# A change to a kernel

A Trainium2 kernel in raw Bass. Each change is traced through the code before it is run; then its result is given, and at the end why.

## The inputs

From the reference program:

~~~python
kernel_name = 'mk_decoder_preln_d2_seqx_r4_66af73'
~~~

The reference program's inputs, by name, type and shape:

~~~text
x: float32 [4, 512, 256]
ctx_1024: float32 [4, 512, 256]
L0_attn_W_attn: float32 [768, 256]
L0_attn_b_attn: float32 [768]
L0_attn_W_proj: float32 [256, 256]
L0_attn_b_proj: float32 [256]
L0_ffn_router_w: float32 [8, 256]
L0_ffn_experts_bias: float32 [8]
L0_ffn_w1: float32 [8, 256, 512]
L0_ffn_w3: float32 [8, 256, 512]
L0_ffn_w2: float32 [8, 512, 256]
L0_ffn_sw1: float32 [1, 256, 512]
L0_ffn_sw3: float32 [1, 256, 512]
L0_ffn_sw2: float32 [1, 512, 256]
L1_attn_W_qkv: float32 [768, 256]
L1_attn_b_qkv: float32 [768]
L1_attn_W_out: float32 [256, 256]
L1_attn_b_out: float32 [256]
L1_xattn_Wq: float32 [256, 256]
L1_xattn_bq: float32 [256]
L1_xattn_Wkv: float32 [256, 512]
L1_xattn_bkv: float32 [512]
L1_xattn_Wo: float32 [256, 256]
L1_xattn_bo: float32 [256]
L1_ffn_gate_w: float32 [8, 256]
L1_ffn_w1: float32 [8, 1024, 256]
L1_ffn_w2: float32 [8, 256, 1024]
L1_ffn_w3: float32 [8, 1024, 256]
~~~

## The kernel

This version passes the check below. Parts that the changes do not touch are left out, as marked.

~~~python
from contextlib import ExitStack
import numpy as np
import concourse.bass as bass
from concourse import mybir
F32 = mybir.dt.float32
F32R = mybir.dt.float32r
BF16 = mybir.dt.bfloat16
I32 = mybir.dt.int32
U32 = mybir.dt.uint32
ALU = mybir.AluOpType
ACT = mybir.ActivationFunctionType
AX = mybir.AxisListType
P = 128
B, T, D = 4, 512, 256
NT = T // P
CC = D // P
H, HD = 16, 16
# ... lines 18 to 23 left out
class Steps:
    def __init__(self, sem, per):
        self.sem, self.per = sem, per
    def begin(self, eng):
        eng.sem_inc(self.sem, self.per)
    def count(self, b, step):
        return (b + 1) * self.per + step + 1
    def wait(self, eng, b, step):
        eng.wait_ge(self.sem, self.count(b, step))
def wait_all(eng, *waits):
    values = [s.count(b, step) for s, b, step in waits]
    for v in values:
        eng.compute_val(v)
    for (s, _, _), v in zip(waits, values):
        eng.wait_ge(s.sem, v)
# ... lines 39 to 42 left out
def attention_slot(b, g, nxt, prev, kind):
    cross = kind == "cross"
    last = (b, g - 1) if g else (prev, NG - 1)
    maxima = (b, g + 2) if g < 2 else (nxt, g - 2)
    rows = (b, g + 1) if g < 3 else (nxt, 0)
# ... lines 48 to 53 left out
        if nxt is not None and j in rests:
# ... lines 55 to 85 left out
        if nxt is not None and j in preps:
# ... lines 87 to 121 left out
def run_attention(eng, kind, do):
    def steps(schedule):
        for kind, b, g, j in schedule:
            if kind in do:
                do[kind](b, g, j)
    steps(attention_prologue(kind))
    for b in range(B):
        for g in range(NG):
            steps(attention_slot(b, g, b + 1 if b + 1 < B else None, b - 1 if b else None, kind))
    steps(attention_tail(B - 1, kind))
def attention(nc, tag, x, const, w, kind):
    cross, causal = kind == "cross", kind == "causal"
    with ExitStack() as ctx:
        def sb(name, shape, dt=F32):
            return ctx.enter_context(nc.sbuf_tensor(f"{tag}_sb_{name}", shape, dt))
        def ps(name, shape, dt=F32):
            return ctx.enter_context(nc.psum_tensor(f"{tag}_{name}", shape, dt))
        def sem(name):
            sems.append(nc.alloc_semaphore(name=f"{tag}_{name}"))
            return sems[-1]
        def steps(name, per):
            return Steps(sem(name), per)
        sems = []
        ctx.callback(nc.all_engine_barrier)
        ctx.callback(nc.clear_and_free_semaphores, sems)
# ... lines 147 to 151 left out
        stats = sb("stats", [P, NT, 6])
        mv = sb("mv", [P, NT, 2])
        rstd = sb("rstd", [P, 2, NT])
        xn = sb("xn", [P, NT, D])
        xnT = sb("xnT", [P, CC, T])
# ... lines 157 to 174 left out
        nothing = sb("nothing", [P, 1])
# ... lines 176 to 186 left out
        ln_stats = steps("ln_stats", 2 * NT)
        ln_rstd = steps("ln_rstd", 2)
        xn_done = steps("xn_done", NT)
# ... lines 190 to 216 left out
        TURNS = 8 * NG * each
        turns = [n % 3 for n in range(TURNS)]
# ... lines 219 to 224 left out
        def scores_read(eng, b, turn):
            for n in range(turn - 1, turn - TURNS, -1):
# ... lines 227 to 229 left out
                if n % each == 0:
                    if not isinstance(of, int) or of >= 0:
                        exp_done.wait(eng, of, 8 * slot + j)
                        return
                else:
                    if slot >= 2:
                        of = of + 1
                    if not isinstance(of, int) or 0 <= of < B:
                        a_max.wait(eng, of, 8 * ((slot + 2) % NG) + j)
# ... lines 239 to 241 left out
        def stacks_wait(eng, b, i):
            if isinstance(b, int) and b == 0:
                return
            for g in (2 * (i % 2), 2 * (i % 2) + 1):
                eng.wait_ge((stacked if i < 2 else kstacked)[g], b * STACKED)
# ... lines 247 to 251 left out
        def in_part(part, chunk, p, e):
            at = 32 * (p % 4) + 16 * e
            return part[at:at + 16, chunk, :].bitcast(F32)
        def in_stack(st, p, e, n):
            at = 64 * e + 16 * n
# ... lines 257 to 259 left out
        def _(sp):
# ... lines 261 to 263 left out
            sp.dma_start(bv[:, :], w["bv"] if cross else w["bv"].to_broadcast([P, D])).then_inc(w_in, 16)
            sp.dma_start(bo[:, :], w["bo"].to_broadcast([P, D])).then_inc(w_in, 16)
            def context_in(b, *_):
# ... lines 267 to 269 left out
            def stack(b, g, _):
                hg = g // 2
                wait_all(sp, (hi_done, b, hg), (lo_done, b, hg), (s_ready, b - 1, 8 * g + 7))
                for p in (2 * g, 2 * g + 1):
                    for e in range(2):
                        for n, part in enumerate((hi, lo, hi)):
                            sp.dma_start(in_stack(qst, p, e, n), in_part(part, hg, p, e)).then_inc(stacked[g], 16)
            def rows(b, g, _):
                row_read.wait(sp, b, g)
# ... lines 279 to 285 stand in the diff
            k_free.begin(pool)
            x_biased.begin(pool)
            if not cross:
                vaug_done.begin(pool)
            def ln(b, *_):
                ln_stats.wait(pool, b, 2 * NT - 1)
                xn_done.wait(pool, b - 1, NT - 1)
                pool.tensor_tensor(rstd[:, 0, :], mv[:, :, 1], const["eps"][:, :], ALU.add).then_inc(ln_rstd.sem, 1)
                ln_rstd.wait(pool, b, 0)
                pool.tensor_tensor(rstd[:, 1, :], rstd[:, 0, :], const["minus_half"][:, :], ALU.pow
                                   ).then_inc(ln_rstd.sem, 1)
# ... lines 297 to 303 left out
            def stack(b, g, _):
# ... lines 305 to 314 left out
            def bias(b, *_):
                if b == 0:
                    pool.wait_ge(w_in, NW * 16)
                xn_done.wait(pool, b, NT - 1)
# ... lines 319 to 333 left out
        def _(dve):
# ... lines 335 to 337 left out
            def ln(b, *_):
                if causal and isinstance(b, int) and b == 1:
                    dve.wait_ge(const["x_in"], 16)
                ln_stats.wait(dve, b - 1, 2 * NT - 1)
                for t in range(NT):
                    dve.bn_stats(stats[:, t, :], x[:, bass.ds(b * NT + t, 1), :]).then_inc(ln_stats.sem, 1)
                ln_stats.wait(dve, b, NT - 1)
                ln_rstd.wait(dve, b - 1, 1)
                xn_done.wait(dve, b - 1, NT - 1)
                dve.memset(nothing[:, :], 0.0)
                for t in range(NT):
                    dve.bn_aggr(mv[:, t, :], stats[:, t, :]).then_inc(ln_stats.sem, 1)
            def normal(b, *_):
                ln_stats.wait(dve, b, 2 * NT - 1)
                ln_rstd.wait(dve, b, 1)
                m_ready.wait(dve, b - 1, 1)
                for t in range(NT):
                    dve.tensor_scalar(xn[:, t, :], x[:, bass.ds(b * NT + t, 1), :], mv[:, t, 0:1],
                                      rstd[:, 1, t:t + 1], ALU.subtract, ALU.mult).then_inc(xn_done.sem, 1)
# ... lines 357 to 389 left out
            def invert(b, g, _):
# ... lines 391 to 393 left out
                dve.reciprocal(rz[:, :, :], by_query[:, :, :, HD]).then_inc(z_read.sem, 1)
# ... lines 395 to 416 left out
            def scale_v(b, g, kt):
# ... lines 418 to 423 left out
                dve.reciprocal(rzsum[:, :, :], zsum[:, n % 4:n % 4 + 2, :]).then_inc(rz_done.sem, 1)
                rz_done.wait(dve, b, w)
                pv_done.wait(dve, b - 1, w)
                at = HD * (g % 2)
                dve.tensor_tensor(vaug[:, kt, GH * g:GH * g + GH, at:at + HD],
# ... lines 429 to 431 left out
                                  ALU.mult).then_inc(vaug_done.sem, 1)
# ... lines 433 to 439 left out
        def _(act):
            for s in (m_act, row_read, hi_done, exp_done, o_copied) + (() if cross else (oT_copied,)):
                s.begin(act)
            def prep(b, use, _):
                m_ready.wait(act, b, use) if not 2 <= use < 6 else None
                if use < 2:
                    act.activation(xnT[:, use, :], m_ps[:, :], ACT.Copy).then_inc(m_act.sem, 1)
# ... lines 447 to 493 left out
        def _(pe):
# ... lines 495 to 502 left out
            def prep(b, use, _):
                reader, step = reads_m(use)
                take_m(reader, b, step)
                if use < 2:
                    xn_done.wait(pe, b, NT - 1)
# ... lines 508 to 521 left out
                else:
                    src = ctxT if cross else xnT
                    for t in (2 * (use - 6), 2 * (use - 6) + 1):
                        at = m_ps[:, (t % 2) * D:(t % 2 + 1) * D]
# ... lines 526 to 531 left out
            def scores_by_query(b, g, j):
# ... lines 533 to 539 left out
                at = scores[turns[turn]]
                for e in range(2):
                    rows = slice(64 * e, 64 * e + 48)
# ... lines 543 to 547 left out
            def masked(at, mask):
                for half in range(2):
                    for e in range(2):
                        rows = slice(64 * e, 64 * e + 64)
# ... lines 552 to 560 left out
            def scores_by_key(b, g, j):
# ... lines 562 to 569 left out
                c0, at = first_col(kt), scores[turns[turn]]
                for e in range(2):
                    rows = slice(64 * e, 64 * e + (48 if cross else 49))
# ... lines 573 to 620 left out
def load_constants(nc, ctx, x, inputs):
    const = {}
    def sb(name, shape, dt=F32):
        const[name] = ctx.enter_context(nc.sbuf_tensor(f"const_{name}", shape, dt))
        return const[name]
    ident, rope, ones = sb("ident", [P, P]), sb("rope", [P, T]), sb("ones", [P, P])
    minus_half, eps = sb("minus_half", [P, NT]), sb("eps", [P, NT])
# ... lines 628 to 640 stand in the diff
        @block.sync
        def _(sp):
            xs = inputs["x"].rearrange("b (t p) d -> p (b t) d", p=P)
            sp.dma_start(x[:, 0:NT, :], xs[:, 0:NT, :]).then_inc(loaded, 16)
            sp.dma_start(ident[:, :], inputs["ident"]).then_inc(loaded, 16)
# ... lines 646 to 665 stand in the diff
        def sb(name, shape, dt=F32):
            return ctx.enter_context(nc.sbuf_tensor(f"{tag}_sb_{name}", shape, dt))
        def ps(name, shape, dt=F32):
            return ctx.enter_context(nc.psum_tensor(f"{tag}_{name}", shape, dt))
        def steps(name, per):
            return Steps(ctx.enter_context(nc.semaphore(f"{tag}_{name}")), per)
        FC = T // P
        stats = sb("stats", [P, NT, 6])
        mv = sb("mv", [P, NT, 2])
        rstd = sb("rstd", [P, 2, NT])
        xn = sb("xn", [P, NT, D])
        xnT = sb("xnT", [P, CC, T])
# ... lines 678 to 681 left out
        nothing = sb("nothing", [P, 1])
        t_ps = ps("t_ps", [P, CC, T])
        g_ps = ps("g_ps", [P, FC, T])
        y_ps = ps("y_ps", [P, 2, 2, D])
        ctxT_in = ctx.enter_context(nc.semaphore(f"{tag}_ctxT_in"))
        ctxN_in = ctx.enter_context(nc.semaphore(f"{tag}_ctxN_in"))
        ln_stats = steps("ln_stats", 2 * NT)
        ln_rstd = steps("ln_rstd", 2)
        xn_done = steps("xn_done", NT)
        t_ready = steps("t_ready", CC)
# ... lines 692 to 698 left out
        def run(eng, do):
# ... lines 700 to 704 left out
            def body(b, nxt):
                step("IN", b)
                step("G", b)
                if nxt is not None:
                    step("LN", nxt)
                step("Y", b, 0)
                if nxt is not None:
                    step("T", nxt)
                step("Y", b, 1)
            batch_body(eng, B, body)
        @block.sync
        def _(sp):
            def context_in(b):
                wait_all(sp, (g_ready, b - 1, FC - 1))
# ... lines 719 to 729 left out
        def _(dve):
            for s in (ln_stats, xn_done, t_read, h_done, x_added):
                s.begin(dve)
            def gate(b):
                for f in range(FC):
                    g_gelu.wait(dve, b, f)
                    y_ready.wait(dve, b - 1, 1)
                    dve.tensor_tensor(h[:, f, :], g_ps[:, f, :], gelu[:, f, :], ALU.mult).then_inc(h_done.sem, 1)
            def add(b, j):
                y_ready.wait(dve, b, j)
                xs = x[:, bass.ds(b * NT + 2 * j, 2), :]
                dve.tensor_tensor(xs, y_ps[:, j, :, :], xs, ALU.add).then_inc(x_added.sem, 1)
            def transposed(b):
                for c in range(CC):
                    t_ready.wait(dve, b, c)
                    g_ready.wait(dve, b - 1, FC - 1)
                    dve.tensor_copy(xnT[:, c, :], t_ps[:, c, :]).then_inc(t_read.sem, 1)
# ... lines 747 to 759 left out
        def _(pe):
            for s in (t_ready, g_ready, y_ready):
                s.begin(pe)
            def transpose(b):
                xn_done.wait(pe, b, NT - 1)
                for c in range(CC):
# ... lines 766 to 769 left out
                    ins.then_inc(t_ready.sem, 1)
            def hidden(b):
                pe.wait_ge(ctxT_in, (b + 1) * 16)
                t_read.wait(pe, b, CC - 1)
# ... lines 774 to 779 left out
            def output(b, j):
                if j == 0:
                    pe.wait_ge(ctxN_in, (b + 1) * 16)
                    h_done.wait(pe, b, FC - 1)
# ... lines 784 to 790 left out
def inverse_deviation(pool, b, mv, rstd, const, ln_stats, ln_rstd, xn_done):
    ln_stats.wait(pool, b, 2 * NT - 1)
    xn_done.wait(pool, b - 1, NT - 1)
    pool.tensor_tensor(rstd[:, 0, :], mv[:, :, 1], const["eps"][:, :], ALU.add).then_inc(ln_rstd.sem, 1)
    ln_rstd.wait(pool, b, 0)
    pool.tensor_tensor(rstd[:, 1, :], rstd[:, 0, :], const["minus_half"][:, :], ALU.pow).then_inc(ln_rstd.sem, 1)
def normalise(dve, b, x, stats, mv, rstd, xn, nothing, ln_stats, ln_rstd, xn_done, xn_read, last_read):
    ln_stats.wait(dve, b - 1, 2 * NT - 1)
    for t in range(NT):
        dve.bn_stats(stats[:, t, :], x[:, bass.ds(b * NT + t, 1), :]).then_inc(ln_stats.sem, 1)
    ln_stats.wait(dve, b, NT - 1)
    ln_rstd.wait(dve, b - 1, 1)
    xn_done.wait(dve, b - 1, NT - 1)
    dve.memset(nothing[:, :], 0.0)
    for t in range(NT):
        dve.bn_aggr(mv[:, t, :], stats[:, t, :]).then_inc(ln_stats.sem, 1)
    ln_stats.wait(dve, b, 2 * NT - 1)
    ln_rstd.wait(dve, b, 1)
    if xn_read is not None:
        xn_read.wait(dve, b - 1, last_read)
    for t in range(NT):
        dve.tensor_scalar(xn[:, t, :], x[:, bass.ds(b * NT + t, 1), :], mv[:, t, 0:1],
                          rstd[:, 1, t:t + 1], ALU.subtract, ALU.mult).then_inc(xn_done.sem, 1)
# ... lines 814 to 821 stand in the diff
        def sb(name, shape, dt=F32):
# ... lines 823 to 831 stand in the diff
        hi1, lo1, hi3, lo3 = (sb(n, [P, 2, CC, width], F32R) for n in ("hi1", "lo1", "hi3", "lo3"))
# ... lines 833 to 839 stand in the diff
                sp.dma_start(raw13[:, n, :, cols],
                             w[name][bass.ds(e, 1), :, cols].rearrange("o (c p) f -> p (o c) f", p=P)
                             ).then_inc(w13_in[f], 16)
        def load_w2(sp, k, e):
            sp.dma_start(raw2[:, k % n2, :, :], w["w2"][bass.ds(e, 1)].rearrange("o (c p) d -> p (o c) d", p=P)
                         ).then_inc(w2_in[k % n2], 16)
# ... lines 846 to 858 stand in the diff
        def ps(name, shape):
            return ctx.enter_context(nc.psum_tensor(f"{tag}_{name}", shape, F32))
        def sem(name):
            return ctx.enter_context(nc.semaphore(f"{tag}_{name}"))
        stats = sb("stats", [P, NT, 6])
        mv = sb("mv", [P, NT, 2])
        rstd = sb("rstd", [P, 2, NT])
        nothing = sb("nothing", [P, 1])
        router = sb("router", [P, CC, E])
        rbias = sb("rbias", [P, E])
        r = {n: sb(n, [P, NTILE, E]) for n in ("lg", "eq", "cand", "oh0", "oh1", "l2", "ab", "df", "keep",
# ... lines 870 to 875 stand in the diff
        expert_f = sb("expert_f", [P, NBLK])
        t_ps = ps("t_ps", [P, CC, T])
        l_ps = ps("l_ps", [P, NTILE, E])
        rank_ps = ps("rank_ps", [P, NTILE, E])
        count_ps = ps("count_ps", [P, E])
        ln_stats = Steps(sem("ln_stats"), 2 * NT)
        ln_rstd = Steps(sem("ln_rstd"), 2)
        xn_done = Steps(sem("xn_done"), NT)
        t_ready = Steps(sem("t_ready"), CC)
        t_read = Steps(sem("t_read"), CC)
        router_in = sem("router_in")
        logits_ready = sem("logits_ready")
        routed = sem("routed")
# ... lines 889 to 894 stand in the diff
            sp.dma_start(router[:, :, :], w["router"].rearrange("(c p) e -> p c e", p=P)).then_inc(router_in, 16)
            sp.dma_start(rbias[:, :], w["router_bias"].to_broadcast([P, E])).then_inc(router_in, 16)
            if shared:
# ... lines 898 to 911 stand in the diff
            for b in range(B):
                for c in range(CC):
                    t_ready.wait(act, b, c)
                    act.activation(xnT[:, c, b * T:(b + 1) * T], t_ps[:, c, :], ACT.Copy).then_inc(t_read.sem, 1)
            if phi:
                for k, name in enumerate(("df", "l2")):
                    act.wait_ge(routed, PHI_EXP[k])
                    act.activation(r[name][:, :, :], r[name][:, :, :], ACT.Exp).then_inc(route_exp, 1)
            else:
                act.wait_ge(routed, TOP2_EXP)
                act.activation(c1["ex"][:, :], c1["ex"][:, :], ACT.Exp).then_inc(route_exp, 1)
        @block.tensor
        def _(pe):
# ... lines 925 to 933 left out
            for b in range(B):
                xn_done.wait(pe, b, NT - 1)
                for c in range(CC):
# ... lines 937 to 940 left out
                    ins.then_inc(t_ready.sem, 1)
# ... lines 942 to 951 left out
            for tile in range(NTILE):
                ins = pe.matmul(count_ps[:, :], const["ones_b"][:, :], both[:, tile, :],
                                start=tile == 0, stop=tile == NTILE - 1)
            ins.then_inc(ranked, 1)
        @block.vector
        def _(dve):
# ... lines 958 to 964 stand in the diff
            step = [0]
            def then(ins):
                step[0] += 1
                ins.then_inc(routed, 1)
                dve.wait_ge(routed, step[0])
            top_two(dve, then, step, const, l_ps, rbias, both, r, c1, weight, phi, route_exp, chosen)
# ... lines 971 to 976 left out
def top_two(dve, then, step, const, l_ps, rbias, both, r, c1, weight, phi, route_exp, chosen):
    def full(t):
# ... lines 979 to 989 left out
    def unmasked_sum(m, ex, drop, out, nexp):
# ... lines 991 to 994 left out
        then(dve.scalar_tensor_tensor(full(keep), full(ab), 0.02, full(keep), ALU.mult, ALU.is_ge))
        if drop is not None:
            then(dve.scalar_tensor_tensor(full(keep), full(drop), 0.0, full(keep), ALU.is_equal, ALU.mult))
        then(dve.tensor_tensor(full(ex), full(lg), wide(c1[m]), ALU.subtract))
        then(dve.tensor_scalar(full(ex), full(ex), 0.0, None, ALU.min))
        assert step[0] == PHI_EXP[nexp - 1], step[0]
# ... lines 1001 to 1007 stand in the diff
    then(dve.scalar_tensor_tensor(full(l2), full(oh0), -3e38, full(lg), ALU.mult, ALU.add))
    top(l2, "m2", oh1)
    then(dve.tensor_tensor(full(both), full(oh0), full(oh1), ALU.add))
    dve.sem_inc(chosen, 1)
    if phi:
        unmasked_sum("m2", l2, oh0, weight[1], 2)
    else:
        then(dve.tensor_tensor(c1["ex"][:, :], c1["m2"][:, :], c1["m1"][:, :], ALU.subtract))
# ... lines 1016 to 1023 stand in the diff
    along = iota[:, 0:E].unsqueeze(1).to_broadcast([P, E, E])
    down = iota[:, 0:E].unsqueeze(2).to_broadcast([P, E, E])
    then(dve.tensor_copy(c8["count"][:, :], count_ps[:, :]))
    then(dve.scalar_tensor_tensor(fills[:, :, :], along, float(BLK),
                                  c8["count"][:, :].unsqueeze(2).to_broadcast([P, E, E]), ALU.mult, ALU.is_lt))
    then(dve.tensor_reduce(c8["used"][:, :], fills[:, :, :], AX.X, ALU.add))
# ... lines 1030 to 1038 left out
        then(dve.tensor_reduce(c1["at"][:, :], r["mine"][:, :, :], AX.X, ALU.add))
        then(dve.tensor_copy(place[k][:, :], c1["at"][:, :]))
# ... lines 1041 to 1045 left out
def run_blocks(eng, nblk, nf, do):
    def step(kind, i, k, f=0):
        if kind in do:
            do[kind](i, k, f)
    def chunks(i, k, f, ahead):
        step("G", i, k, f)
        h_first = nf > 2 and f == nf - 1
        if h_first:
            step("H", i, k, f)
        if ahead:
            step("W", i, k + 1, f)
        if nf == 2:
            step("V", i, k, f)
        if not h_first:
            step("H", i, k, f)
    def body(i, k, after):
        for f in range(2, nf):
            chunks(i, k, f, after >= 1)
        for t in range(BLK // P):
            if after:
                chunks(i, k + 1, t, after >= 2)
            if t == 0 and after >= 2:
                step("T", i, k + 2)
            step("Y", i, k, t)
        if after and nf > 2:
            for f in range(nf):
                step("V", i, k + 1, f)
    for kind in ("T", "C") if do.get("rows first") else ("C", "T"):
        step(kind, 0, 0)
    for f in range(2):
        chunks(0, 0, f, True)
        if f == 0:
            step("T", 0, 1)
    turns = (nblk - 2) // 2
    with eng.Fori(0, turns) as i:
        body(i, 0, 2)
        body(i, 1, 2)
    for n in range(2 * turns, nblk):
        body(turns, n - 2 * turns, min(2, nblk - 1 - n))
def experts(nc, tag, x, const, FC, xnT, buffers, scatter, routed=None, out=None, first=None):
    NF = FC // 2
# ... lines 1087 to 1094 stand in the diff
        def ps(name, shape):
            return ctx.enter_context(nc.psum_tensor(f"{tag}_x{name}", shape, F32))
        def sem(name):
            return ctx.enter_context(nc.semaphore(f"{tag}_x{name}"))
        silu = sb("silu", [P, 2, 2 * BLK])
        h = sb("h", [P, 2, 2 * BLK])
        h_hi = sb("h_hi", [P, 2, FC, BLK], F32R)
        h_lo = sb("h_lo", [P, 2, FC, BLK], F32R)
# ... lines 1103 to 1123 stand in the diff
        rows_split = Steps(sem("rows_split"), 2)
        rows_done = Steps(sem("rows_done"), 2)
        w13_split = Steps(sem("w13_split"), 2 * NF)
        w13_done = Steps(sem("w13_done"), 2 * NF)
        w2_split = Steps(sem("w2_split"), 2 * NF)
        w2_done = Steps(sem("w2_done"), 2 * NF)
        g_ready = Steps(sem("g_ready"), 2 * NF)
        g_silu = Steps(sem("g_silu"), 2 * NF)
        h_made = Steps(sem("h_made"), 2 * NF)
        h_split = Steps(sem("h_split"), 2 * NF)
# ... lines 1134 to 1139 stand in the diff
        @block.sync
        def _(sp):
            if not routed:
                e = sp.value_load(first[0][0:1, 0:1], min_val=0, max_val=E - 1)
                for f in range(NF):
                    w13_done.wait(sp, 0, f)
# ... lines 1146 to 1157 stand in the diff
                sp.sem_inc(w2_free, 1)
                load_w2(sp, k + 2, e)
            def ahead(i, k, after):
                if after >= 2:
                    e = expert(i, k + 2)
                    if n2 == 2:
                        load_next_w2(i, k, e)
                    for f in range(2, NF):
                        wait_all(sp, (w13_done, i, (k + 1) * NF + f))
                        load_w13(sp, e, f)
                if after >= 3:
                    first = expert(i, k + 3)
# ... lines 1170 to 1183 stand in the diff
            if not routed[4]:
                for f in range(NF):
                    load_w13(sp, e, f)
                load_w2(sp, 0, e)
            if n2 == 2:
                load_w2(sp, 1, then)
# ... lines 1190 to 1206 stand in the diff
            if n2 == 1:
                w2_done.wait(sp, 0, NF - 1)
                load_w2(sp, 1, then)
            loops = (nblk - 4) // 2
            with sp.Fori(0, loops) as i:
                ahead(i, 0, 4)
# ... lines 1213 to 1241 stand in the diff
            if n2 == 1 or not routed:
                return loads(i, k)
            return 1 + i + k // 2 + (1 if routed[4] and k % 2 == 0 else 0)
        @block.scalar
        def _(act):
            for s in (rows_split, w13_split, w2_split, g_silu, h_split):
                s.begin(act)
            def rows_of(i, k, _):
                if routed:
                    t_ready.wait(act, i, k)
# ... lines 1252 to 1286 left out
        def _(dve):
# ... lines 1288 to 1317 left out
            def rest_h(i, k, f):
# ... lines 1319 to 1321 left out
                at = (slice(None), k % 2, slice(2 * f, 2 * f + 2), slice(None))
                dve.tensor_tensor(h_lo[at].rearrange("p c n -> p (c n)"), h[:, f % 2, :],
                                  h_hi[at].bitcast(F32).rearrange("p c n -> p (c n)"), ALU.subtract
                                  ).then_inc(h_done.sem, 1)
            def output(i, k, t):
                if t < BLK // P - 1:
# ... lines 1328 to 1351 stand in the diff
                s.begin(pe)
            def transpose(i, k, _):
                pe.wait_ge(rows_in[k % 2], (i + k // 2 + 1) * 16)
                rows_done.wait(pe, i, k - 2)
                for c in range(CC):
                    for t in range(BLK // P):
                        ins = pe.transpose(t_ps[:, k % 2, c, t * P:(t + 1) * P],
                                           rows[:, k % 2, t, c * P:(c + 1) * P], const["ident"][:, :])
                ins.then_inc(t_ready.sem, 1)
# ... lines 1361 to 1382 left out
            def output(i, k, t):
                buf2 = k % n2 if routed else 0
                if t == 0:
# ... lines 1386 to 1390 left out
                    y_read.wait(pe, i, k - 2)
# ... lines 1392 to 1401 left out
        const = load_constants(nc, ctx, x, inputs)
# ... lines 1403 to 1416 left out
def layout(i):
    a = {"x": i["x"], "ctx": i["ctx_1024"], "ctxT": i["ctx_1024"].transpose(0, 2, 1)}
    at = np.arange(P)
    a["ident"] = np.eye(P, dtype=np.float32)
    a["rope"] = np.tile(rope_factor().T, (P // HD, 1))
    whole = np.stack([a["ident"], np.where(at[None] > at[:, None], NEG, 0),
# ... lines 1423 to 1428 stand in the diff
        if cross:
            rows = rows.transpose(0, 2, 1, 3, 4)
        return rows.reshape(NG // 2, P, D).transpose(1, 0, 2)
    def attn(tag, wt, bias, wout, bout):
        a[tag + "_wqkv"] = wt
        a[tag + "_bqk"] = bias[0:2 * D].reshape(2 * CC, P).T
# ... lines 1435 to 1461 left out
~~~

## The check

Each version is built for the chip and then run in the instruction-level simulator with its race detector on. The run must end, and the outputs must be finite and agree with the reference within bounds. A version can fail by a data race, a semaphore race, a deadlock, NaN or inf, wrong values, a read of memory that it has not written, or a refusal by the build. The simulator fills memory that was never written with NaN and refuses most reads of bytes that still belong to an earlier tile. The race detector takes semaphore waits and drains, with what follows from them, as order. Queue order serves between TensorE's matmuls and transposes, except in the row-tile case below; on another engine it does not order a compute instruction's write after an earlier compute instruction's read, whatever the distance. It also counts as data races, when nothing orders them, two engines on one PSUM bank and 32-partition quadrant, reads included; two matmuls from different row tiles of one tiling mode into one bank and quadrant; and two Pool instructions in which different Q7 cores both read or both write the same 16 partitions, the cores being counted from each operand's start partition. A wait on an engine's compute instruction covers its earlier compute instructions. Most reads of SBUF or PSUM bytes last written under another tensor's name are refused, padding included.

## Change 1, to the kernel above

~~~diff
--- before.py
+++ after.py
@@ -279,7 +279,11 @@
                 for i in range(GH):
                     sp.dma_start(qst[64 * (i % 2) + 48:64 * (i % 2) + 49, 2 * g + i // 2, :].bitcast(F32),
                                  mT[i:i + 1, g, :].bitcast(F32)).then_inc(row_in[g], 16)
-            run_attention(sp, kind, {"STACK": stack} | ({"LN1": context_in} if cross else {"M": rows}))
+            def blanks(b, *_):
+                if b:
+                    blank_rows(sp, const, 1, slice((b - 1) * NBLK // (B - 1), b * NBLK // (B - 1)))
+            run_attention(sp, kind, {"STACK": stack} | ({"LN1": context_in} if cross else {"M": rows})
+                          | ({"LN1": blanks} if kind == "full" else {}))
         @block.gpsimd
         def _(pool):
             ln_rstd.begin(pool)
@@ -628,13 +632,15 @@
     halves = sb("halves", [P, 3, 2, P])
     iota = sb("iota", [P, 32])
     before = sb("before", [P, P])
-    zeros = sb("zeros", [P, D])
-    for name in ("rows", "outs"):
-        const[name + "_dram"] = nc.dram_tensor(name + "_dram", (NBLK * BLK, D), F32, kind="Internal").ap()
+    blank = sb("blank", [P, BLK // P, REC])
+    token = sb("token", [P, NTILE + BLK // P])
+    for n in range(2):
+        const[f"rows{n}"] = nc.dram_tensor(f"rows{n}_dram", (NBLK * BLK, REC), F32, kind="Internal").ap()
+        const[f"sum{n}"] = nc.dram_tensor(f"sum{n}_dram", (B * T + BLK, D), F32, kind="Internal").ap()
     ident_b, mask_q, mask_k = (sb(n, [P, 2, P], BF16) for n in ("ident_b", "mask_q", "mask_k"))
     before_b, ones_b = (sb(n, [P, P], BF16) for n in ("before_b", "ones_b"))
     const["x_in"] = ctx.enter_context(nc.semaphore("x_in"))
-    const["rows_zeroed"] = ctx.enter_context(nc.semaphore("rows_zeroed"))
+    const["rows_blank"] = [ctx.enter_context(nc.semaphore(f"rows_blank{n}")) for n in range(2)]
     loaded = ctx.enter_context(nc.semaphore("const_loaded"))
     made = ctx.enter_context(nc.semaphore("const_made"))
     with nc.Block() as block:
@@ -646,20 +652,23 @@
             sp.dma_start(rope[:, :], inputs["rope"]).then_inc(loaded, 16)
             sp.dma_start(halves[:, :, :, :], inputs["halves"]).then_inc(loaded, 16)
             sp.dma_start(iota[:, :], inputs["iota"]).then_inc(loaded, 16)
+            sp.dma_start(token[:, :], inputs["token"]).then_inc(loaded, 16)
             sp.dma_start(before[:, :], inputs["before"]).then_inc(loaded, 16)
             sp.dma_start(x[:, NT:, :], xs[:, NT:, :]).then_inc(const["x_in"], 16)
         @block.vector
         def _(dve):
-            dve.memset(zeros[:, :], 0.0).then_inc(made, 1)
+            dve.memset(blank[:, :, :], 0.0).then_inc(made, 1)
             dve.memset(ones[:, :], 1.0).then_inc(made, 1)
             dve.memset(minus_half[:, :], -0.5).then_inc(made, 1)
             dve.memset(eps[:, :], EPS).then_inc(made, 1)
-            dve.wait_ge(loaded, 6 * 16)
+            dve.wait_ge(loaded, 7 * 16)
+            dve.wait_ge(made, 1)
+            dve.tensor_copy(blank[:, :, ID], token[:, NTILE:]).then_inc(made, 1)
             for n, half in enumerate((ident_b, mask_q, mask_k)):
                 dve.tensor_copy(half[:, :, :], halves[:, n, :, :]).then_inc(made, 1)
             dve.tensor_copy(before_b[:, :], before[:, :]).then_inc(made, 1)
             dve.memset(ones_b[:, :], 1.0).then_inc(made, 1)
-            dve.wait_ge(made, 9)
+            dve.wait_ge(made, 10)
     return const
 def geglu(nc, tag, x, const, w):
     with ExitStack() as ctx:
@@ -814,8 +823,14 @@
 E, TOP = 8, 2
 BLK = 256
 NTILE = B * NT
-GATHER = 4
 NBLK = (B * T * TOP - E) // BLK + E
+ID, WT, REC = D, D + 1, D + 2
+def blank_rows(nc_queue, const, layer, part=slice(0, NBLK)):
+    rows = const[f"rows{layer}"].rearrange("(n t p) d -> p n t d", p=P, t=BLK // P)
+    for t in range(BLK // P):
+        nc_queue.dma_start(rows[:, part, t, :],
+                           const["blank"][:, t, :].unsqueeze(1).to_broadcast([P, part.stop - part.start, REC])
+                           ).then_inc(const["rows_blank"][layer], 16)
 def moe(nc, tag, x, const, w, width, phi, shared, out=None):
     FC = width // P
     with ExitStack() as ctx:
@@ -823,9 +838,9 @@
             return ctx.enter_context(nc.sbuf_tensor(f"{tag}_sb_{name}", shape, dt))
         def sem(name):
             return ctx.enter_context(nc.semaphore(f"{tag}_{name}"))
-        xn = sb("xn", [P, B, NT, D])
-        weight = [sb(f"weight{k}", [P, NTILE]) for k in range(TOP)]
+        xn = sb("xn", [P, B, NT, REC])
         place = [sb(f"place{k}", [P, NTILE], U32) for k in range(TOP)]
+        weight1 = sb("weight1", [P, NTILE])
         block_expert = sb("block_expert", [P, NBLK], I32)
         n2 = 2 if FC == 4 else 1
         raw13, raw2 = sb("raw13", [P, 2, CC, width]), sb("raw2", [P, n2, FC, D])
@@ -833,7 +848,7 @@
         hi2, lo2 = (sb(n, [P, n2, FC, D], F32R) for n in ("hi2", "lo2"))
         w13_in = [sem(f"w13_in{f}") for f in range(FC // 2)]
         w2_in = [sem(f"w2_in{k}") for k in range(n2)]
-        scattered = sem("scattered")
+        scattered = [sem(f"scattered{k}") for k in range(2)]
         def load_w13(sp, e, f):
             cols = slice(2 * f * P, (2 * f + 2) * P)
             for n, name in enumerate(("w1", "w3")):
@@ -846,13 +861,13 @@
         buffers = (raw13, raw2, (hi1, lo1), (hi3, lo3), (hi2, lo2), w13_in, w2_in)
         with ExitStack() as early:
             xnT = early.enter_context(nc.sbuf_tensor(f"{tag}_sb_xnT", [P, CC, B * T], F32))
-            routing(nc, tag, x, const, w, phi, shared, xn, xnT, weight, place, block_expert, load_w13, load_w2)
+            routing(nc, tag, x, const, w, phi, shared, xn, xnT, weight1, place, block_expert, load_w13, load_w2)
             if shared:
-                experts(nc, tag + "s", x, const, FC, xnT, buffers, scatter=(xn, place, scattered),
+                experts(nc, tag + "s", x, const, FC, xnT, buffers, scatter=(xn, weight1, place, scattered),
                         first=(block_expert, load_w13, load_w2))
-        experts(nc, tag, x, const, FC, None, buffers, scatter=(xn, place, scattered),
-                routed=(weight, block_expert, load_w13, load_w2, shared), out=out)
-def routing(nc, tag, x, const, w, phi, shared, xn, xnT, weight, place, block_expert, load_w13, load_w2):
+        experts(nc, tag, x, const, FC, None, buffers, scatter=(xn, weight1, place, scattered),
+                routed=(None, block_expert, load_w13, load_w2, shared), out=out)
+def routing(nc, tag, x, const, w, phi, shared, xn, xnT, weight1, place, block_expert, load_w13, load_w2):
     with ExitStack() as ctx:
         def sb(name, shape, dt=F32):
             return ctx.enter_context(nc.sbuf_tensor(f"{tag}_sb_{name}", shape, dt))
@@ -870,6 +885,7 @@
                                                "row", "mine")}
         both = sb("both", [P, NTILE, E], BF16)
         c1 = {n: sb(n, [P, NTILE]) for n in ("m1", "m2", "first", "ex", "den", "at")}
+        weight = [xn[:, :, :, WT].rearrange("p b t -> p (b t)"), weight1[:, :]]
         c8 = {n: sb(n, [P, E]) for n in ("count", "used", "start", "end")}
         c88 = {n: sb(n, [P, E, E]) for n in ("fills", "before")}
         ends = sb("ends", [P, NBLK, E])
@@ -889,6 +905,8 @@
         route_exp = sem("route_exp")
         chosen = sem("chosen")
         ranked = sem("ranked")
+        noted = sem("noted")
+        summed = sem("summed")
         block = ctx.enter_context(nc.Block())
         @block.sync
         def _(sp):
@@ -898,14 +916,19 @@
                 for f in range(w["w1"].shape[2] // P // 2):
                     load_w13(sp, E, f)
                 load_w2(sp, 0, E)
-                sp.dma_start(const["rows_dram"].rearrange("(n p) d -> p n d", p=P),
-                             const["zeros"][:, :].unsqueeze(1).to_broadcast([P, NBLK * BLK // P, D])
-                             ).then_inc(const["rows_zeroed"], 16)
+                blank_rows(sp, const, 0)
+            else:
+                sp.dma_start(const["sum1"][0:B * T].rearrange("(n p) d -> p n d", p=P), x[:, :, :]).then_inc(summed, 16)
         @block.gpsimd
         def _(pool):
             ln_rstd.begin(pool)
             for b in range(B):
                 inverse_deviation(pool, b, mv, rstd, const, ln_stats, ln_rstd, xn_done)
+            pool.tensor_copy(xn[:, :, :, ID].rearrange("p b t -> p (b t)"), const["token"][:, 0:NTILE]
+                             ).then_inc(noted, 1)
+            if not shared:
+                pool.wait_ge(summed, 16)
+            pool.wait_ge(noted, 1)
         @block.scalar
         def _(act):
             t_read.begin(act)
@@ -958,7 +981,7 @@
             for s in (ln_stats, xn_done):
                 s.begin(dve)
             for b in range(B):
-                normalise(dve, b, x, stats, mv, rstd, xn[:, b, :, :], nothing, ln_stats, ln_rstd, xn_done,
+                normalise(dve, b, x, stats, mv, rstd, xn[:, b, :, 0:D], nothing, ln_stats, ln_rstd, xn_done,
                           None, None)
             dve.wait_ge(logits_ready, B)
             dve.wait_ge(router_in, 32)
@@ -1001,7 +1024,7 @@
         dve.wait_ge(route_exp, nexp)
         then(dve.tensor_tensor(full(ex), full(ex), full(keep), ALU.mult))
         then(dve.tensor_reduce(c1["den"][:, :], full(ex), AX.X, ALU.add))
-        then(dve.reciprocal(out[:, :], c1["den"][:, :]))
+        then(dve.reciprocal(out, c1["den"][:, :]))
     top(lg, "m1", oh0)
     if phi:
         unmasked_sum("m1", r["df"], None, weight[0], 1)
@@ -1016,8 +1039,8 @@
         assert step[0] == TOP2_EXP
         dve.wait_ge(route_exp, 1)
         then(dve.tensor_scalar(c1["den"][:, :], c1["ex"][:, :], 1.0, None, ALU.add))
-        then(dve.reciprocal(weight[0][:, :], c1["den"][:, :]))
-        then(dve.tensor_tensor(weight[1][:, :], c1["ex"][:, :], weight[0][:, :], ALU.mult))
+        then(dve.reciprocal(weight[0], c1["den"][:, :]))
+        then(dve.tensor_tensor(weight[1], c1["ex"][:, :], weight[0], ALU.mult))
 def placement(dve, then, const, rank_ps, count_ps, r, c1, c8, c88, ends, expert_f, place, block_expert):
     iota = const["iota"]
     fills, before = c88["fills"], c88["before"]
@@ -1087,8 +1110,9 @@
     nblk = NBLK if routed else B * T // BLK
     raw13, raw2, (hi1, lo1), (hi3, lo3), (hi2, lo2), w13_in, w2_in = buffers
     n2 = 2 if NF == 2 else 1
-    xn, place, scattered = scatter
+    xn, weight1, place, scattered = scatter
     scatter_here = not routed or not routed[4]
+    blanks = BLK // P * (1 if not routed else B - 1)
     with ExitStack() as ctx:
         def sb(name, shape, dt=F32):
             return ctx.enter_context(nc.sbuf_tensor(f"{tag}_sb_x{name}", shape, dt))
@@ -1103,21 +1127,17 @@
         rows_hi = sb("rows_hi", [P, 2, CC, BLK], F32R)
         rows_lo = sb("rows_lo", [P, 2, CC, BLK], F32R)
         if routed:
-            rows = sb("rows", [P, 2, BLK // P, D])
+            rows = sb("rows", [P, 2, BLK // P, REC])
             y = sb("y", [P, 2, BLK // P, D])
-            back = [xn[:, :, :, :].rearrange("p b t d -> p (b t) d")]
-            if 2 * CC * FC * P >= NTILE * D:
-                back.append(raw13[:, :, :, :].rearrange("p n c f -> p (n c f)").rearrange("p (t d) -> p t d", d=D))
-            else:
-                back.append(sb("back", [P, NTILE, D])[:, :, :])
+            note = sb("note", [P, 2, BLK // P, REC - D])
             t_ps = ps("t_ps", [P, 2, CC, BLK])
         g_ps = ps("g_ps", [P, 2, 2, 2 * BLK])
         y_ps = ps("y_ps", [P, 2, BLK // P, D])
         if routed:
             rows_in = [sem(f"rows_in{k}") for k in range(2)]
             stored = [sem(f"stored{k}") for k in range(2)]
-            gathered = [sem(f"gathered{n}") for n in range(NTILE // GATHER)]
-            added = sem("added")
+            x_in = sem("x_in")
+            noted = Steps(sem("noted"), 2)
             w2_free = sem("w2_free")
             out_stored = sem("out_stored")
             t_ready = Steps(sem("t_ready"), 2)
@@ -1134,6 +1154,10 @@
         h_done = Steps(sem("h_done"), 2 * NF)
         y_ready = Steps(sem("y_ready"), 2)
         y_read = Steps(sem("y_read"), 2)
+        summed = sem("summed")
+        reweighed = sem("reweighed")
+        layer = 1 if out is not None else 0
+        rows_dram, total = const[f"rows{layer}"], const[f"sum{layer}"]
         block = ctx.enter_context(nc.Block())
         def two_chunks(t, k, f):
             return t[:, k, :, 2 * f * P:(2 * f + 2) * P]
@@ -1146,12 +1170,17 @@
                     first[1](sp, e, f)
                 w2_done.wait(sp, 0, NF - 1)
                 first[2](sp, 0, e)
+                for n in range(nblk):
+                    y_read.wait(sp, n // 2, n % 2)
+                    sp.dma_start(total[n * BLK:(n + 1) * BLK].rearrange("(t p) d -> p t d", p=P), x[:, 2 * n:2 * n + 2, :]
+                                 ).then_inc(summed, 16)
+                sp.wait_ge(summed, nblk * 16)
                 return
             _, block_expert, load_w13, load_w2, _ = routed
             def expert(i, k):
                 return sp.value_load(block_expert[0:1, bass.ds(i * 2 + k, 1)], min_val=0, max_val=E - 1)
             def load_rows(i, k):
-                sp.dma_start(rows[:, k % 2, :, :], const["rows_dram"][bass.ds((i * 2 + k) * BLK, BLK), :].rearrange(
+                sp.dma_start(rows[:, k % 2, :, :], rows_dram[bass.ds((i * 2 + k) * BLK, BLK), :].rearrange(
                     "(t p) d -> p t d", p=P)).then_inc(rows_in[k % 2], 16)
             def load_next_w2(i, k, e):
                 wait_all(sp, (w2_done, i, (k + 2 - n2) * NF + NF - 1))
@@ -1170,14 +1199,11 @@
                     wait_all(sp, (w13_done, i, (k + 2) * NF))
                     load_w13(sp, first, 0)
                 if after >= 4:
-                    wait_all(sp, (t_ready, i, k + 2))
+                    wait_all(sp, (t_ready, i, k + 2), (noted, i, k + 2))
                     load_rows(i, k + 4)
                 if after >= 3:
                     wait_all(sp, (w13_done, i, (k + 2) * NF + 1))
                     load_w13(sp, first, 1)
-                wait_all(sp, (y_read, i, k))
-                sp.dma_start(const["outs_dram"][bass.ds((i * 2 + k) * BLK, BLK), :].rearrange("(t p) d -> p t d", p=P),
-                             y[:, k % 2, :, :]).then_inc(stored[k % 2], 16)
                 if after >= 2 and n2 == 1:
                     load_next_w2(i, k, e)
             e, then = expert(0, 0), expert(0, 1)
@@ -1190,17 +1216,18 @@
             for f in range(NF):
                 w13_done.wait(sp, 0, f)
                 load_w13(sp, then, f)
-            for k in range(2):
-                sp.sem_inc(stored[k], 16)
-            sp.wait_ge(scattered, TOP * NTILE * 16)
+            for half in range(2):
+                sp.wait_ge(scattered[half], TOP * NTILE // 2 * 16)
             load_rows(0, 0)
             load_rows(0, 1)
             t_ready.wait(sp, 0, 0)
+            noted.wait(sp, 0, 0)
             load_rows(0, 2)
             e = expert(0, 2)
             w13_done.wait(sp, 0, NF)
             load_w13(sp, e, 0)
             t_ready.wait(sp, 0, 1)
+            noted.wait(sp, 0, 1)
             load_rows(0, 3)
             w13_done.wait(sp, 0, NF + 1)
             load_w13(sp, e, 1)
@@ -1213,29 +1240,51 @@
                 ahead(i, 1, 4)
             for n in range(2 * loops, nblk):
                 ahead(loops, n - 2 * loops, min(4, nblk - 1 - n))
-            if out is not None:
+            for k in range(2):
+                sp.wait_ge(stored[k], ((nblk + 1 - k) // 2 + 1) * 32)
+            if out is None:
                 for b in range(B):
-                    sp.wait_ge(added, (b + 1) * NT * TOP)
-                    sp.dma_start(out[b].rearrange("(t p) d -> p t d", p=P), x[:, b * NT:(b + 1) * NT, :]
-                                 ).then_inc(out_stored, 16)
-                sp.wait_ge(out_stored, B * 16)
+                    sp.dma_start(x[:, b * NT:(b + 1) * NT, :],
+                                 total[b * T:(b + 1) * T].rearrange("(t p) d -> p t d", p=P)).then_inc(x_in, 16)
+                sp.wait_ge(x_in, B * 16)
+            else:
+                sp.dma_start(out.rearrange("b t d -> (b t) d"), total[0:B * T]).then_inc(out_stored, 16)
+                sp.wait_ge(out_stored, 16)
         @block.gpsimd
         def _(pool):
             if scatter_here:
-                pool.wait_ge(const["rows_zeroed"], 16)
-                for tile in range(NTILE):
-                    for k in range(TOP):
-                        pool.indirect_dma_start(const["rows_dram"], bass.IndirectOffsetOnAxis(
-                            ap=place[k][:, tile:tile + 1], axis=0), xn[:, tile // NT, tile % NT, :], None
-                            ).then_inc(scattered, 16)
-            if routed:
-                for k in range(2):
-                    pool.wait_ge(stored[k], ((nblk + 1 - k) // 2 + 1) * 16)
-                for tile in range(NTILE):
-                    for k in range(TOP):
-                        pool.indirect_dma_start(back[k][:, tile, :], None, const["outs_dram"],
-                                                bass.IndirectOffsetOnAxis(ap=place[k][:, tile:tile + 1], axis=0)
-                                                ).then_inc(gathered[tile // GATHER], 16)
+                pool.wait_ge(const["rows_blank"][layer], blanks * 16)
+                for k in range(TOP):
+                    for half in range(2):
+                        tiles = range(half * NTILE // 2, (half + 1) * NTILE // 2)
+                        if k:
+                            pool.wait_ge(scattered[half], NTILE // 2 * 16)
+                            pool.tensor_copy(xn[:, half * B // 2:(half + 1) * B // 2, :, WT].rearrange("p b t -> p (b t)"),
+                                             weight1[:, tiles.start:tiles.stop]).then_inc(reweighed, 1)
+                            pool.wait_ge(reweighed, half + 1)
+                        for tile in tiles:
+                            pool.indirect_dma_start(rows_dram, bass.IndirectOffsetOnAxis(
+                                ap=place[k][:, tile:tile + 1], axis=0), xn[:, tile // NT, tile % NT, :], None
+                                ).then_inc(scattered[half], 16)
+            if not routed:
+                return
+            noted.begin(pool)
+            for k in range(2):
+                pool.sem_inc(stored[k], 32)
+            def notes(i, k, _):
+                pool.wait_ge(rows_in[k % 2], (i + k // 2 + 1) * 16)
+                y_read.wait(pool, i, k - 2)
+                pool.tensor_copy(note[:, k % 2, :, :], rows[:, k % 2, :, D:REC]).then_inc(noted.sem, 1)
+            def add_up(i, k, t):
+                if t < BLK // P - 1:
+                    return
+                y_read.wait(pool, i, k)
+                pool.wait_ge(stored[(k + 1) % 2], (i + (k + 1) // 2) * 32 + (0 if k % 2 else 32))
+                for t in range(BLK // P):
+                    pool.indirect_dma_start(total, bass.IndirectOffsetOnAxis(
+                        ap=note[:, k % 2, t, 0:1].bitcast(U32), axis=0), y[:, k % 2, t, :], None,
+                        compute_op=ALU.add).then_inc(stored[k % 2], 16)
+            run_blocks(pool, nblk, NF, {"T": notes, "Y": add_up})
         def loads(i, k):
             return 1 + (i * 2 + k + (1 if routed[4] else 0) if routed else 0)
         def w2_loads(i, k):
@@ -1328,24 +1377,16 @@
                     return
                 y_ready.wait(dve, i, k)
                 if routed:
-                    dve.wait_ge(stored[k % 2], (i + k // 2 + 1) * 16)
-                    ins = dve.tensor_copy(y[:, k % 2, :, :], y_ps[:, k % 2, :, :])
+                    dve.wait_ge(stored[k % 2], (i + k // 2 + 1) * 32)
+                    noted.wait(dve, i, k)
+                    ins = dve.tensor_tensor(y[:, k % 2, :, :], y_ps[:, k % 2, :, :],
+                                            note[:, k % 2, :, WT - D].unsqueeze(2).to_broadcast([P, BLK // P, D]), ALU.mult)
                 else:
                     xs = x[:, bass.ds(i * 4 + 2 * k, 2), :]
                     ins = dve.tensor_tensor(xs, y_ps[:, k % 2, :, :], xs, ALU.add)
                 ins.then_inc(y_read.sem, 1)
             run_blocks(dve, nblk, NF, {"C": prepare, "G": hidden, "H": rest_h, "T": rows_of, "Y": output}
                        | ({"W": rest_w13, "V": rest_w2} if routed else {"rows first": True}))
-            if routed:
-                for tile in range(NTILE):
-                    for k in range(TOP):
-                        if k == 0 and tile % GATHER == 0:
-                            dve.wait_ge(gathered[tile // GATHER], GATHER * TOP * 16)
-                        if k:
-                            dve.wait_ge(added, tile * TOP + 1)
-                        dve.scalar_tensor_tensor(x[:, tile, :], back[k][:, tile, :],
-                                                 routed[0][k][:, tile:tile + 1], x[:, tile, :], ALU.mult, ALU.add
-                                                 ).then_inc(added, 1)
         @block.tensor
         def _(pe):
             for s in (g_ready, y_ready) + ((t_ready,) if routed else ()):
@@ -1423,6 +1464,8 @@
                       np.where(at[None] < at[:, None], NEG, 0)]).astype(np.float32)
     a["halves"] = np.tile(whole.reshape(3, 2, P // 2, P).transpose(2, 0, 1, 3), (2, 1, 1, 1))
     a["iota"] = np.tile(np.arange(32, dtype=np.float32), (P, 1))
+    a["token"] = np.ascontiguousarray((at[:, None] + P * np.arange(NTILE + BLK // P)[None]).astype(np.int32)
+                                      ).view(np.float32)
     a["before"] = (at[:, None] < at[None]).astype(np.float32)
     def by_two_groups(wt, cross):
         rows = wt.reshape(NG // 2, 2, GH, HD, D)
~~~

### Trace

1. The diff, in order.
- Attention SP: `blanks` at LN1 for kind "full" blanks a slice of `rows1` per batch b=1..3.
- Constants: `zeros` becomes `blank` [P,2,258]; new `token` [P,NTILE+2]; DRAM `rows0/1`, `sum0/1`; `rows_blank[0..1]`; `loaded` 7*16, `made` 10.
- MoE: `xn` gains columns ID=256, WT=257; `weight[0]` lives in xn's WT column, `weight1` is separate; `scattered` becomes two semaphores.
- Routing: `blank_rows(…,0)` if shared, else `sum1` is loaded from x; Pool writes the ID column.
- Experts: the gather and DVE add go; `note`, `noted`, `reweighed`, `summed` arrive; Pool accumulates by indirect DMA into `total`, and the result is read from it.
- Layout: `token`.

2. Constants. Loads on `loaded`: x, ident, rope, halves, iota, token, before: 7, matching `7 * 16`. Increments of `made`: blank, ones, minus_half, eps (4), blank ID (5), three halves (8), before_b (9), ones_b (10). `made>=1` before the ID copy is met by the blank memset, the first to complete on DVE's strict FIFO. The copy takes `token[:, NTILE:]`, [P,2], into [P,2]. The ids are int32 bits seen as F32, about 2048: denormals. Would an F32 copy on DVE or Pool keep them? The Trainium skill records subnormals kept in PSUM adds and bit-pattern arithmetic treating subnormals linearly; nothing states a flush. Same-dtype copies should return the same bits.

3. Blank tokens: NTILE = 16, so tokens 2048..2303 for the two pad tiles, unique within a block's partition and t. `sum` has B*T+BLK = 2304 rows, so every index is in bounds. Rows of a block: is each id unique within one indirect DMA? One expert block holds distinct tokens, since a token's two experts differ. Row position p of tile t gets blank id 2048+128t+p, also distinct. Duplicates are absent.

4. Blank coverage. NBLK = (4096-8)//256+8 = 15+8 = 23. The parts at b=1,2,3: 0–7, 7–15, 15–23, all 23 blocks. Each emits two DMAs of 16: (B-1)*2*16 = 96; `blanks` = 2*3 = 6, times 16 = 96. For layer 0, blanks=2, 32. Does "LN1" run for b as a Python integer? `for b in range(B)` in `run_attention` is a Python loop, with nxt = b+1, so LN1 plausibly occurs once per batch; the schedule lines are left out. `context_in` already uses LN1 for b. Kinds: layer 1 needs a "full" attention before it; the top level is left out. `ID` and `blank_rows` are module names defined before execution.

5. Layer 0 scatter. `shared` is the layer with routing's `blank_rows(sp, const, 0)`, and the scatter sits in the shared experts call, `out=None`, layer=0: `rows_blank[0]` 32, `rows0`. In layer 1 shared is false, `scatter_here` holds with `routed[4]` false, blanks=6. In the shared call the `layer` expression uses `out`, None, giving 0, as does the routed call unless `out` is given there. Whether the layer with `out` is the non-shared one is a left-out line; routing's `sum1` agrees with it.

6. sum0 initialisation: the SP of the shared call stores x after `y_read.wait(sp, n // 2, n % 2)`, with nblk = 8, and waits `summed` 8*16. Tiles 2n..2n+1 of x are rows n*256.. of the batch order: x tile index is b*NT+t, token = 128*tile+p. Consistent with the token id p+128*tile. y_read's count is (i+1)*2+k+1, and its `begin` adds 2. Sum rows 2048..2303 are never written before the accumulate. An accumulating DMA reads its destination: blank ids land there.

7. Question: does the read of `total` rows 2048+ count as never written? With `compute_op=ALU.add`, the accumulate "reads its destination and writes it later" by the Trainium skill's DMA page. No printed line writes `sum{n}` beyond row B*T: `sum1` gets `[0:B * T]`, `sum0` gets n*BLK up to 2048. DRAM `Internal` is memory; the check says unwritten memory is NaN. NaN + 0 stays NaN in rows 2048+, which are never read by outputs: x_in reads `total[b*T:(b+1)*T]`, out reads `[0:B * T]`. Whether a read in an accumulate is refused as never-written, or NaN flagged, depends on how the simulator treats it: the check's list names "NaN or inf" and "a read of memory that it has not written". SBUF-filled NaN suggests the fill carries the rule, and these NaNs stay in the discarded rows. A risk, not closed by a line.

8. xn's ID column. Pool copies `token` into xn ID after `inverse_deviation`, increments routing's `noted`. xn columns 0:D are written by DVE, WT by DVE; the columns are disjoint. Pool waits `noted` and the Block ends; the next Block starts after. WT is written by `then(dve.reciprocal(weight[0],…))`, ordered by routed. The rearrange `p b t -> p (b t)` has b stride NT*REC, t stride REC: it merges.

9. Scatter with k. Half 0: tiles 0–7 scatter k=0, `scattered[0]` to 128; half 1 likewise. Then k=1, half 0: wait `scattered[0]` >= 8*16 = 128, so all eight reads finished; copy weight1 over WT for batches 0–1 (`half*B//2` = 0..2), 8 tiles; `reweighed` 1; scatter 8 more. Final 256 = TOP*NTILE//2*16, matching SP's wait. Each wait covers all increments possible at that value. The two halves' weights: no mix.

10. SP waits `scattered` before `load_rows`, in the shared layer from the earlier block. Rows tile [P,2,2,258] from `rows_dram` by "(t p) d": fine. PE reads only c*P columns 0..255. Blank rows are zeros with WT 0, so y is 0 there.

11. `notes`: Pool waits rows_in[k%2] at (i+k//2+1)*16 and y_read(i,k-2), then copies [P,2,2]. Begin 2 for `noted`. SP's `load_rows(i,k+4)` waits t_ready and noted for k+2, the last readers of that slot. Body n: T is called at k+2 with Y after; order on Pool for block 0: T0, T1, then T2 before Y(0,0)? In `body`, `step("T", i, k + 2)` at t==0 precedes Y(t=0) and Y(t=1). Pool's `notes(0,2)` waits y_read(0,0). note slot 0 is also read by the DMA of add_up(0), issued only at Y(0,1), after notes(0,2).

12. So does notes(0,2) overwrite note slot 0 before add_up(0) uses its ids? Pool's schedule for k=0: T0, T1, [chunks no-ops], T(0,2), Y(0,0), Y(0,1). notes(0,2) copies block 2's ids into `note[:, 0]` after y_read for block 0. Then add_up(0) with `note[:, 0, t, 0:1]` scatters block 0's y to block 2's tokens. The argument order must be checked: `body(i, k, after)`: loop `for t in range(BLK // P)`: at t=0, `if after: chunks(i, k+1, 0,…)`, then `if t == 0 and after >= 2: step("T", i, k + 2)`, then `step("Y", i, k, t)`. `run_blocks(pool, …, {"T": notes, "Y": add_up})` has no reorder; `add_up` returns for t=0. T(k+2) precedes Y(k,1) on Pool.

13. Deadlock test of the same place: notes(0,2) waits rows_in[0] >= 32, i.e. load of block 2, which SP issues after t_ready(0,0) and noted(0,0): met. y_read(0,0) is DVE's output(0,0,1), needing noted(0,0), y_ready and stored. DVE's T rows_of(0,2) needs PE's T, needing rows_in: met. Nothing hangs; Pool proceeds with the wrong ids.

14. Is there a race besides? notes(0,3) overwrites slot 1 after y_read(0,1), with add_up(0) issued on slot 0 meanwhile. add_up(0)'s DMA reads note slot 0 until stored[0] rises; notes(0,4) writes it after y_read(0,2). DVE's output(0,2) waits stored[0] >= (0+1+1)*32 = 64, the 32 seed plus add_up(0)'s 32, so y_read(0,2) covers that read. No race. add_up(1) waits stored[0] >= (0+1)*32 = 32, while the seed is already 32.

15. That count: k=1: (i+1)*32+0 = 32 at i=0. It must cover block 0's adds, which would be 64. k=0, i=0: stored[1] >= 0*32+32 = 32, the seed: right. k=0, i=1 needs block 1's adds, 64: (1+0)*32+32 = 64, right. For k=1: (i+(k+1)//2) = 1, so 32, plus 0 = 32. Block 0's adds make 64, so the wait misses them.

16. Correction check: with (k+1)//2 = 1 and `0 if k % 2 else 32`, the value at i=0,k=1 is 32 and the seed is 32. So block 1's accumulates are not ordered after block 0's, both on `total`. A token can stand in both blocks (its two experts), and rows 2048+ are named by several. Two accumulates in flight on the same DRAM are unordered by queue, per the Trainium skill's DMA page. DVE's y_read(0,1) does not wait for stored[0] at 64 either. A later wait, notes(0,3) before Y(0,1), needs y_read(0,1) and rows_in[1] for block 3, whose loads do not depend on stored; that supplies no order.

17. Ranking. The ids of step 12 are overwritten on every schedule, giving finite misplaced sums. The unordered accumulates of steps 15–16 are also present on every schedule, on one DRAM tensor, and the race detector meets them while the run is in progress, at block 1, before any output is compared. The unwritten pad rows of `total` are a lesser risk. The forecast is a data race between accumulating DMAs into `sum0`, with wrong values behind it.

Verdict before the run: it fails with a data race (chance of passing: 4 in 100).

### Result

The version failed with a data race.

~~~text
RaceCondition: Single-core race (core 0)
READ(l0m_sb_xnote) without proper synchronization with prior op WRITE(l0m_sb_xnote) which is Pool instruction #298, but this READ is only synchronized with Pool instructions through #297.
Prior Instruction I-6669 :  PL TensorCopy wait:S[l0m_xy_read]>=R[Pool_tmp_6666] out=[dt.float32@l0m_sb_xnote_set:[[8, 128], [1, 4]]] in=[dt.float32@l0m_sb_xrows_set+256:[[1032, 128], [258, 2], [1, 2]]]  update:S[l0m_xnoted]++1
Current Instruction I-6678 :  PL DMACopy out=[dt.float32@sum0_dram_set:[[256, 2304], [1, 256]]] in=[dt.float32@l0m_sb_xy_set:[[1024, 128], [1, 256]], dt.uint32@l0m_sb_xnote_set:[[8, 128], [1, 1]], R[Pool_last_index_6676]] queue=qPoolDynamic mode=Copy oob_is_err=True cce_op=AluOpType.add single_packet=False ant_dge_precooked=False  update:S[l0m_xstored0]+=16
~~~

## Why change 1 failed

Another version passed the same check. Against the failing version (the hunks that bear on the fault; one other is left out):

~~~diff
--- before.py
+++ after.py
@@ -1099,12 +1099,8 @@
         chunks(0, 0, f, True)
         if f == 0:
             step("T", 0, 1)
-    turns = (nblk - 2) // 2
-    with eng.Fori(0, turns) as i:
-        body(i, 0, 2)
-        body(i, 1, 2)
-    for n in range(2 * turns, nblk):
-        body(turns, n - 2 * turns, min(2, nblk - 1 - n))
+    for n in range(nblk):
+        body(n // 2, n % 2, min(2, nblk - 1 - n))
 def experts(nc, tag, x, const, FC, xnT, buffers, scatter, routed=None, out=None, first=None):
     NF = FC // 2
     nblk = NBLK if routed else B * T // BLK
@@ -1129,7 +1125,7 @@
         if routed:
             rows = sb("rows", [P, 2, BLK // P, REC])
             y = sb("y", [P, 2, BLK // P, D])
-            note = sb("note", [P, 2, BLK // P, REC - D])
+            note = sb("note", [P, 4, BLK // P, REC - D])
             t_ps = ps("t_ps", [P, 2, CC, BLK])
         g_ps = ps("g_ps", [P, 2, 2, 2 * BLK])
         y_ps = ps("y_ps", [P, 2, BLK // P, D])
@@ -1269,20 +1261,22 @@
             if not routed:
                 return
             noted.begin(pool)
-            for k in range(2):
-                pool.sem_inc(stored[k], 32)
             def notes(i, k, _):
                 pool.wait_ge(rows_in[k % 2], (i + k // 2 + 1) * 16)
-                y_read.wait(pool, i, k - 2)
-                pool.tensor_copy(note[:, k % 2, :, :], rows[:, k % 2, :, D:REC]).then_inc(noted.sem, 1)
+                if 2 * i + k >= 4:
+                    y_read.wait(pool, i, k - 4)
+                pool.tensor_copy(note[:, (2 * i + k) % 4, :, :], rows[:, k % 2, :, D:REC]).then_inc(noted.sem, 1)
             def add_up(i, k, t):
                 if t < BLK // P - 1:
                     return
+                noted.wait(pool, i, k)
                 y_read.wait(pool, i, k)
-                pool.wait_ge(stored[(k + 1) % 2], (i + (k + 1) // 2) * 32 + (0 if k % 2 else 32))
+                n = 2 * i + k
+                if n:
+                    pool.wait_ge(stored[(n - 1) % 2], ((n - 1) // 2 + 1) * 32)
                 for t in range(BLK // P):
                     pool.indirect_dma_start(total, bass.IndirectOffsetOnAxis(
-                        ap=note[:, k % 2, t, 0:1].bitcast(U32), axis=0), y[:, k % 2, t, :], None,
+                        ap=note[:, (2 * i + k) % 4, t, 0:1].bitcast(U32), axis=0), y[:, k % 2, t, :], None,
                         compute_op=ALU.add).then_inc(stored[k % 2], 16)
             run_blocks(pool, nblk, NF, {"T": notes, "Y": add_up})
         def loads(i, k):
@@ -1377,10 +1371,11 @@
                     return
                 y_ready.wait(dve, i, k)
                 if routed:
-                    dve.wait_ge(stored[k % 2], (i + k // 2 + 1) * 32)
+                    if 2 * i + k >= 2:
+                        dve.wait_ge(stored[k % 2], (2 * i + k) // 2 * 32)
                     noted.wait(dve, i, k)
                     ins = dve.tensor_tensor(y[:, k % 2, :, :], y_ps[:, k % 2, :, :],
-                                            note[:, k % 2, :, WT - D].unsqueeze(2).to_broadcast([P, BLK // P, D]), ALU.mult)
+                                            note[:, (2 * i + k) % 4, :, WT - D].unsqueeze(2).to_broadcast([P, BLK // P, D]), ALU.mult)
                 else:
                     xs = x[:, bass.ds(i * 4 + 2 * k, 2), :]
                     ins = dve.tensor_tensor(xs, y_ps[:, k % 2, :, :], xs, ALU.add)
~~~

`body` calls `step("T", i, k + 2)` at t==0, before the `step("Y", i, k, t)` whose last t does the work in `add_up`. On Pool, `notes` for block k+2 therefore copies into `note[:, k % 2, :, :]`, the slot that still holds block k's ids, and `add_up` for block k then takes its offsets from that slot. Only `y_read` and `stored` are waited on there, never `noted`. The message prints this pair: I-6669 writes the first `note` slot, and I-6678 reads it with synchronisation only through #297.

The repair cures it. `note` gets four slots indexed `(2 * i + k) % 4`, so block k+2 writes elsewhere. `noted.wait(pool, i, k)` orders the block's own copy before the read. `y_read` at k-4 and the `stored` wait for block n-1 protect reuse of a slot. The unrolled `run_blocks` makes `i` a number that can be taken modulo 4. The wait alone would not cover the copy of block k+2.

The deciding rule is the message's: issue order on Pool did not serve. The Trainium skill's GPSIMD page agrees that consecutive Pool instructions are not a barrier between Q7 cores. A chip would be harmed: once the copy lands first, block k's sums go to block k+2's tokens (not run).

The trace in hindsight. The outcome was reached by a wrong pair: accumulates on `sum0`, where the message names `note`. Step 12 found the lines but read them as wrong values.

Step 14's "No race." holds for the pair it examines, the copy for block 4 against `add_up` for block 0. What steps 12 to 14 missed is that the copy for block k+2 and `add_up` for block k touch one slot with no semaphore wait between, which is itself a race.

Step 17 is false in "the race detector meets them … at block 1": block 0's `note` read comes earlier in Pool's order. Its "on every schedule" for the overwrite is not supported, since the message leaves copy and read unordered.

Steps 15 and 16 recount correctly: 32 is the seed, 64 was needed. No run shows that fault; the passing version waits `((n - 1) // 2 + 1) * 32` without a seed.

The pass settles step 7's pad rows and step 2's id copies for the simulator only. Steps 4 and 5 rested on left-out lines.

To carry over. When a Pool DMA takes offsets from a buffer that a Pool copy fills, check for a semaphore wait between copy and DMA, and walk the pipeline's call order to see whether a later block's copy reuses the slot first.
